# A change to a kernel

A Trainium2 kernel in Tile for eight cores. Each change is traced through the code before it is run; then its result is given, and at the end why.

## The inputs

From the reference program:

~~~python
kernel_name = 'mk_macaron_d1_jaxref_r8_a8f6b9'
_drawn_inputs = setup_float32
def setup_float32(seed: int=0):
    np.random.seed(seed)
    _w = jnp.asarray
    def _L0_attn_setup():
        import jax, jax.numpy as jnp
        import numpy as np
        B, L = (2, 512)
        D_MODEL, D_INNER, D_STATE, D_CONV, DT_RANK = (128, 256, 16, 4, 64)
        EPS = 1e-05
        key = jax.random.key(0)
        ks = jax.random.split(key, 8)
        s = lambda k, shape, scale=0.02: jax.random.normal(k, shape, jnp.float32) * scale
        A_init = jnp.tile(jnp.arange(1, D_STATE + 1, dtype=jnp.float32), (D_INNER, 1))
        return {'x': jax.random.normal(ks[0], (B, L, D_MODEL), jnp.float32), 'W_in': s(ks[1], (D_MODEL, 2 * D_INNER)), 'conv_w': s(ks[2], (D_INNER, D_CONV), 0.2), 'conv_b': jnp.zeros((D_INNER,), jnp.float32), 'W_x': s(ks[3], (D_INNER, DT_RANK + 2 * D_STATE)), 'W_dt': s(ks[4], (DT_RANK, D_INNER), 0.1), 'b_dt': jnp.full((D_INNER,), -4.6, jnp.float32), 'A_log': jnp.log(A_init), 'D_skip': jnp.ones((D_INNER,), jnp.float32), 'W_out': s(ks[5], (D_INNER, D_MODEL)), 'ln_g': jnp.ones((D_MODEL,), jnp.float32), 'ln_b': jnp.zeros((D_MODEL,), jnp.float32)}
    _L0_attn_in = _L0_attn_setup()
    def _L0_ffn_setup():
        import jax, jax.numpy as jnp
        import numpy as np
        B, S, DIM, FFN, E = (4, 256, 128, 512, 8)
        key = jax.random.key(0)
        k0, k1, k2, k3 = jax.random.split(key, 4)
        scale = 0.02
        return {'hidden_states': jax.random.normal(k0, (B, S, DIM), jnp.float32), 'router_w': jax.random.normal(k1, (DIM, E), jnp.float32) * scale, 'router_b': jnp.zeros((E,), jnp.float32), 'w1': jax.random.normal(k2, (E, DIM, 2 * FFN), jnp.float32) * scale, 'w2': jax.random.normal(k3, (E, FFN, DIM), jnp.float32) * scale}
    _L0_ffn_in = _L0_ffn_setup()
    _d = {'L0_attn_x': _L0_attn_in['x'], 'L0_attn_W_in': _L0_attn_in['W_in'], 'L0_attn_conv_w': _L0_attn_in['conv_w'], 'L0_attn_conv_b': _L0_attn_in['conv_b'], 'L0_attn_W_x': _L0_attn_in['W_x'], 'L0_attn_W_dt': _L0_attn_in['W_dt'], 'L0_attn_b_dt': _L0_attn_in['b_dt'], 'L0_attn_A_log': _L0_attn_in['A_log'], 'L0_attn_D_skip': _L0_attn_in['D_skip'], 'L0_attn_W_out': _L0_attn_in['W_out'], 'L0_attn_ln_g': _L0_attn_in['ln_g'], 'L0_attn_ln_b': _L0_attn_in['ln_b'], 'L0_ffn_router_w': _L0_ffn_in['router_w'], 'L0_ffn_router_b': _L0_ffn_in['router_b'], 'L0_ffn_w1': _L0_ffn_in['w1'], 'L0_ffn_w2': _L0_ffn_in['w2']}
    _x0 = _d['L0_attn_x']
    _d['L0_attn_x'] = jax.random.normal(jax.random.fold_in(jax.random.key(0), 1), (2, 1024, 128), dtype=_x0.dtype)
    del _x0
    return _d
def setup_float32(seed=0):
    import zlib
    import numpy as np
    out = dict(_drawn_inputs(seed))
    spreads = {'L0_attn_conv_b': (0.0, 0.1),
     'L0_attn_b_dt': (-4.599999904632568, 0.6),
     'L0_attn_D_skip': (1.0, 0.2),
     'L0_attn_ln_g': (1.0, 0.2),
     'L0_attn_ln_b': (0.0, 0.1),
     'L0_ffn_router_b': (0.0, 0.8)}
    factors = {'L0_attn_W_x': 8.0,
     'L0_attn_W_dt': 8.0,
     'L0_attn_A_log': 8.0,
     'L0_ffn_router_w': 8.0,
     'L0_ffn_w1': 8.0,
     'L0_ffn_w2': 8.0}
    for name, (base, spread) in spreads.items():
        noise = np.random.default_rng([zlib.crc32(name.encode()), seed]).standard_normal(out[name].shape)
        drawn = base * np.exp(spread * noise) if base else spread * noise
        out[name] = jnp.asarray(drawn.astype(out[name].dtype))
    for name, factor in factors.items():
        out[name] = (out[name] * factor).astype(out[name].dtype)
    return out
def setup_inputs():
    return {k: jnp.asarray(v).astype(jnp.bfloat16) for k, v in setup_float32(0).items()}
~~~

## The kernel

This version passes the check below.

~~~python
import concourse.bass as bass
from concourse import mybir
from concourse.libnrt import (
    PhysicalAddress,
    get_dma_mask_from_physical,
    logical_to_physical_core_id,
)
from concourse.kernels.custom_comms.operand import DstId, remote_transfer
F32 = mybir.dt.float32
F16 = mybir.dt.float16
BF = mybir.dt.bfloat16
U32 = mybir.dt.uint32
I32 = mybir.dt.int32
ACTF = mybir.ActivationFunctionType
ALU = mybir.AluOpType
POOL = mybir.EngineType.Pool
PEE = mybir.EngineType.PE
P = 128
T = 256
NE = 8
S = 16
SH = 8
BL = 64
NOV = 3
NB = NE + NOV
SLOTS = NB * BL
NG = NE // 2 + NOV
ENG = 16
RM = 12582912.0
ACTE = mybir.EngineType.Activation
DVEE = mybir.EngineType.DVE
def input_shard_spec():
    return {
        "L0_attn_x": ("core_a", ("core_b", "hbm"), None),
        "L0_attn_A_log": (("core_b", "hbm"), None),
    }
def phys_of(arm, rank):
    base = arm.logical - arm.logical % 8
    return logical_to_physical_core_id(base + rank, arm.node_id_4, trn_type="TRN2")
def engines(ps, pds, per):
    taken, out = 0, []
    for pd in pds:
        free = get_dma_mask_from_physical(ps, pd) & ~taken
        mine = [e for e in range(ENG) if free >> e & 1][:per]
        assert len(mine) == per
        m = sum(1 << e for e in mine)
        taken |= m
        out.append(m)
    return out
def send(tcc, arm, moves, sem, per):
    ps = arm.pa.phys
    pds = [phys_of(arm, r) for r, _, _ in moves]
    masks = engines(ps, pds, per)
    tr = []
    for (r, src, dst), pd, m in zip(moves, pds, masks):
        pa = PhysicalAddress.from_phys(pd)
        tr.append(
            remote_transfer(
                dst_ids=[DstId(rid=pa.rid, pnc=pa.pnc)],
                dma_engine_mask=m,
                remote_sem=sem.sem,
                src=src,
                dst=dst,
            )
        )
    tcc.remote_dma_fused(tr)
def kernel(tc, ins, outs):
    nc = tc.nc
    with (
        tc.tile_pool(name="sb", bufs=1) as sb,
        tc.tile_pool(name="rot", bufs=3) as rot,
        tc.tile_pool(name="dr", bufs=1, space=bass.MemoryType.DRAM) as dr,
        tc.manual_schedule(engines={ACTE, POOL, PEE, DVEE}),
    ):
        build(tc, nc, ins, outs, sb, rot, dr)
def build(tc, nc, ins, outs, sb, rot, dr):
    V, A, G, PE, SP = nc.vector, nc.scalar, nc.gpsimd, nc.tensor, nc.sync
    full = lambda t: t[tuple(slice(None) for _ in t.shape)]
    g = lambda k: full(ins["L0_attn_" + k])
    r = lambda k: full(ins["L0_ffn_" + k])
    out = full(outs[0])
    def st(name, shape, dt=F16):
        return sb.tile(shape, dt, name=name)
    def psum(name):
        return tc.tile_pool(name=name, bufs=1, space=bass.MemoryType.PSUM)
    def mm(o, l, x, a=True, z=True):
        PE.matmul(o, lhsT=l, rhs=x, start=a, stop=z)
    LNEXP = "natural_log_exp_and_others"
    x_sb = st("x_sb", [P, 2, P], BF)
    SP.dma_start(out=x_sb[:], in_=g("x")[0].rearrange("(p j) d -> p j d", j=2))
    rw = st("rw", [P, NE], BF)
    A.dma_start(out=rw[:], in_=r("router_w"))
    rb = st("rb", [P, NE], BF)
    A.dma_start(out=rb[:], in_=r("router_b").partition_broadcast(P))
    A.preload_act_table_set(LNEXP)
    w1 = st("w1", [P, NE, 1024], BF)
    w2 = st("w2", [P, NE, 4, P], BF)
    for e in range(0, NE, 2):
        SP.dma_start(out=w1[:, e:e + 2, :], in_=r("w1")[e:e + 2].rearrange("e p f -> p e f"))
    for e in range(0, NE, 2):
        SP.dma_start(out=w2[:, e:e + 2], in_=r("w2")[e:e + 2].rearrange("e (p k) d -> p e k d", k=4))
    w_in = st("w_in", [P, 512], BF)
    SP.dma_start(out=w_in[:], in_=g("W_in"))
    cw = st("cw", [P, 256, 4], BF)
    SP.dma_start(out=cw[:], in_=g("conv_w").partition_broadcast(P))
    w_x = st("w_x", [P, 2, 96], BF)
    SP.dma_start(out=w_x[:], in_=g("W_x").rearrange("(h p) c -> p h c", p=P))
    w_dt = st("w_dt", [64, 256], BF)
    SP.dma_start(out=w_dt[:], in_=g("W_dt"))
    a_log = st("a_log", [P, SH], BF)
    for hf in range(2):
        SP.dma_start(out=a_log[hf * 64:(hf + 1) * 64, :], in_=g("A_log")[:, hf * SH:(hf + 1) * SH])
    w_out = st("w_out", [P, 2, P], BF)
    SP.dma_start(out=w_out[:], in_=g("W_out").rearrange("(h p) c -> p h c", p=P))
    vecs = st("vecs", [2, 3, P], BF)
    for i, k in enumerate(("conv_b", "b_dt", "D_skip")):
        SP.dma_start(out=vecs[:, i, :], in_=g(k).rearrange("(h p) -> h p", p=P))
    ln_g = st("ln_g", [P, P], BF)
    SP.dma_start(out=ln_g[:], in_=g("ln_g").partition_broadcast(P))
    ln_b = st("ln_b", [P, P], BF)
    SP.dma_start(out=ln_b[:], in_=g("ln_b").partition_broadcast(P))
    imprecise = dict(allow_small_or_imprecise_dtypes=True)
    ones16 = st("ones16", [P, P])
    V.memset(ones16[:], 1.0)
    fill = st("fill", [P, 256])
    V.memset(fill[:], 0.0)
    eps = st("eps", [P, 1], F32)
    V.memset(eps[:], 1e-5)
    nrm8 = st("nrm8", [P, NE], F32)
    V.memset(nrm8[:], -RM)
    id16 = st("id16", [P, P])
    G.affine_select(out=id16[:], in_=ones16[:], pattern=[[-1, P]], compare_op=ALU.is_equal,
                    fill=0.0, base=0, channel_multiplier=1)
    dconst = st("dconst", [P, NE], F32)
    G.iota(dconst[:], pattern=[[-BL, NE]], base=NE * BL - BL, channel_multiplier=0, **imprecise)
    V.tensor_scalar(dconst[:], dconst[:], BL * RM, None, ALU.add)
    U16 = st("U16", [P, P])
    G.affine_select(out=U16[:], in_=ones16[:], pattern=[[1, P]], compare_op=ALU.is_gt,
                    fill=0.0, base=0, channel_multiplier=-1)
    iota8 = st("iota8", [P, NE], U32)
    G.iota(iota8[:], pattern=[[1, NE]], base=0, channel_multiplier=0)
    e64 = st("e64", [P, 2, NE])
    G.iota(e64[:, 0, :], pattern=[[BL, NE]], base=0, channel_multiplier=0, **imprecise)
    G.memset(e64[:, 1, :], -BL / 2)
    G.affine_select(out=e64[:], in_=e64[:], pattern=[[0, 2], [0, NE]], compare_op=ALU.is_equal,
                    fill=0.0, base=0, channel_multiplier=1)
    iotaS = st("iotaS", [P, SLOTS])
    G.iota(iotaS[:], pattern=[[1, SLOTS]], base=0, channel_multiplier=0, **imprecise)
    iota3 = st("iota3", [1, NOV], F32)
    G.iota(iota3[:], pattern=[[1, NOV]], base=0, channel_multiplier=0, **imprecise)
    slotp = st("slotp", [P, NG], F32)
    G.iota(slotp[:, 0:4], pattern=[[P, 4]], base=0, channel_multiplier=1, **imprecise)
    G.iota(slotp[:, 4:NG], pattern=[[BL, NOV]], base=NE * BL, channel_multiplier=1, **imprecise)
    ysb = st("ysb", [P, NG, P])
    V.memset(ysb[:, 4:NG, :], 0.0)
    rcs = st("rcs", [P, 1, NE], F32)
    halo = st("halo", [2, 2, 2, P])
    dtA = st("dtA", [P, 4, T], F32)
    UA = st("UA", [P, 4, 2, 64])
    BA = st("BA", [P, 4, 2, S])
    CA = dr.tile([S, 4, T], F16, name="CA")
    Y = st("Y", [P, 2, T])
    fin = st("fin", [P, 8, 2, P], BF)
    V.memset(halo[:], 0.0)
    V.memset(fin[:], 0.0)
    def warm(us, tile_):
        for _ in range(int(us * 3.5)):
            mm(tile_[:, 0:256], ones16[:], fill[:])
    def rstd(mv, tag, sd=False):
        rs = rot.tile([P, 2, 2], F32, name="rs" + tag)
        A.activation(rs[:, 0, :], mv[:, :, 1], ACTF.Ln, bias=eps[:])
        if sd:
            A.activation(rs[:, 1, :], rs[:, 0, :], ACTF.Exp, scale=0.5)
        A.activation(rs[:, 0, :], rs[:, 0, :], ACTF.Exp, scale=-0.5)
        return rs[:, 0, :], rs[:, 1, :]
    def stats(src, tag, mid=(None, None)):
        sb_ = rot.tile([P, 2, 6], F32, name="st" + tag)
        mv = rot.tile([P, 2, 2], F32, name="mv" + tag)
        for j in range(2):
            V.bn_stats(sb_[:, j, :], src(j))
            if mid[j]:
                mid[j]()
        for j in range(2):
            V.bn_aggr(mv[:, j, :], sb_[:, j, :])
        return mv
    def ffn(*args, **kw):
        with psum("psf") as ps:
            ffn_body(ps, *args, **kw)
    def ffn_body(ps, parts, src, res, dst, tag, xdt, mid=(None, None)):
        def bank():
            return ps.tile([P, 512], F32, name="q" + tag, bufs=6)
        def acc():
            return ps.tile([P, 512], F32, name="acc" + tag, bufs=2)
        first = tag == "1"
        np_ = len(parts)
        xT = rot.tile([P, np_, T], xdt, name="xT" + tag, bufs=1)
        pts = [bank() for _ in parts]
        warm(1.6 if first else 1.4, pts[0])
        if first:
            pr = acc()
            mm(pr[:, 0:NE], ones16[:], rw[:])
        mv = stats(src, "f", mid)
        for part, pt in zip(parts, pts):
            for j in range(2):
                mm(pt[:, j * P:(j + 1) * P], part[:, j, :], id16[:])
        for i in range(np_ - 1):
            A.copy(xT[:, i, :], pts[i][:, 0:T])
        rs, sd = rstd(mv, "f", True)
        if first:
            V.tensor_copy(rcs[:, 0, :], pr[:, 0:NE])
        kk = rot.tile([P, 2, NE], F32, name="kk")
        kb = rot.tile([P, 2, NE], F32, name="kb")
        V.tensor_tensor(out=kk[:], in0=rcs[:].to_broadcast([P, 2, NE]), in1=mv[:, :, 0:1].to_broadcast([P, 2, NE]), op=ALU.mult)
        V.tensor_copy(xT[:, np_ - 1, :], pts[-1][:, 0:T])
        V.tensor_tensor(out=kb[:], in0=rb[:].unsqueeze(1).to_broadcast([P, 2, NE]), in1=sd.unsqueeze(2).to_broadcast([P, 2, NE]), op=ALU.mult)
        V.tensor_tensor(out=kk[:], in0=kb[:], in1=kk[:], op=ALU.subtract)
        pl = acc()
        warm(0.3, pl)
        for j in range(2):
            for i in range(np_):
                mm(pl[:, j * NE:(j + 1) * NE], xT[:, i, j * P:(j + 1) * P], rw[:], i == 0, i == np_ - 1)
        lg = rot.tile([P, 2, NE], F32, name="lg")
        V.tensor_tensor(out=lg[:], in0=pl[:, 0:2 * NE].rearrange("p (j e) -> p j e", j=2), in1=kk[:], op=ALU.add)
        mx = rot.tile([P, 2, 8], F32, name="mx")
        mi = rot.tile([P, 2, 8], U32, name="mi")
        oh = rot.tile([P, 2, NE], F16, name="oh")
        for j in range(2):
            V.max(mx[:, j, :], lg[:, j, :])
        for j in range(2):
            V.max_index(mi[:, j, :], mx[:, j, :], lg[:, j, :])
        V.tensor_tensor(out=oh[:], in0=iota8[:].unsqueeze(1).to_broadcast([P, 2, NE]),
                        in1=mi[:, :, 0:1].to_broadcast([P, 2, NE]), op=ALU.is_equal)
        pk = acc()
        cs = pk[:, 0:2 * NE].rearrange("p (j e) -> p j e", j=2)
        cq = pk[:, 2 * NE:4 * NE].rearrange("p (j e) -> p j e", j=2)
        cnt = pk[:, 4 * NE:5 * NE]
        warm(0.8, pk)
        mm(cnt, ones16[:], e64[:, 1, :], True, False)
        mm(cnt, ones16[:], oh[:, 0, :], False, False)
        mm(cnt, ones16[:], oh[:, 1, :], False, True)
        for tgt, base in ((cs, False), (cq, True)):
            for j in range(2):
                if base:
                    mm(tgt[:, j, :], ones16[:], e64[:, 0, :], True, False)
                if j:
                    mm(tgt[:, j, :], ones16[:], oh[:, 0, :], not base, False)
                mm(tgt[:, j, :], U16[:], oh[:, j, :], not base and not j, True)
        nmr = rot.tile([P, 2], F32, name="nmr")
        nmx = rot.tile([P, 2], F32, name="nmx")
        V.scalar_tensor_tensor(out=nmr[:], in0=mv[:, :, 0], scalar=-1.0, in1=rs, op0=ALU.mult, op1=ALU.mult)
        V.scalar_tensor_tensor(out=nmx[:], in0=mx[:, :, 0], scalar=-1.0, in1=rs, op0=ALU.mult, op1=ALU.mult)
        xn = rot.tile([P, 2, P], F16, name="xn")
        for j in range(2):
            A.activation(xn[:, j, :], src(j), ACTF.Identity, bias=nmr[:, j:j + 1], scale=rs[:, j:j + 1])
        ex = rot.tile([P, 2, NE], F32, name="ex")
        sm = rot.tile([P, 2], F32, name="sm")
        mp = rot.tile([P, 2], F32, name="mp")
        for j in range(2):
            A.activation(ex[:, j, :], lg[:, j, :], ACTF.Exp, bias=nmx[:, j:j + 1], scale=rs[:, j:j + 1], accum_out=sm[:, j:j + 1])
        A.preload_act_table_set("silu_and_others")
        ov = rot.tile([P, NE], F32, name="ov")
        inc = rot.tile([P, NE], F32, name="inc")
        dd = rot.tile([P, NE], F32, name="dd")
        V.tensor_scalar(ov[:], cnt, (1.0 - 1e-3) / BL, RM, ALU.mult, ALU.add)
        V.tensor_tensor_scan(out=inc[:], data0=nrm8[:], data1=ov[:], initial=0.0, op0=ALU.add, op1=ALU.add)
        V.scalar_tensor_tensor(out=dd[:], in0=ov[:], scalar=float(-BL), in1=dconst[:], op0=ALU.mult, op1=ALU.add)
        V.scalar_tensor_tensor(out=dd[:], in0=inc[:], scalar=float(BL), in1=dd[:], op0=ALU.mult, op1=ALU.add)
        gq = rot.tile([P, 2, NE], F32, name="gq")
        V.scalar_tensor_tensor(out=gq[:], in0=cs, scalar=float(BL), in1=dd[:].unsqueeze(1).to_broadcast([P, 2, NE]),
                               op0=ALU.is_ge, op1=ALU.mult)
        V.tensor_tensor(out=gq[:], in0=cq, in1=gq[:], op=ALU.add)
        V.tensor_tensor(out=gq[:], in0=gq[:], in1=oh[:], op=ALU.mult)
        pos = rot.tile([P, 2], F32, name="pos")
        V.reduce_sum(pos[:], gq[:], axis=mybir.AxisListType.X)
        OH = rot.tile([P, 2, SLOTS], F16, name="OH", bufs=1)
        cuts = ((0, 256), (256, SLOTS))
        for lo, hi in cuts:
            for j in range(2):
                V.tensor_scalar(OH[:, j, lo:hi], iotaS[:, lo:hi], pos[:, j:j + 1], None, ALU.is_equal)
        p16 = rot.tile([P, 2], F16, name="p16")
        A.copy(p16[:], pos[:])
        xs = rot.tile([P, SLOTS], F16, name="xs", bufs=1)
        ga, gb = bank(), bank()
        warm(1.3, ga)
        for gx, (lo, hi) in zip((ga, gb), cuts):
            for j in range(2):
                mm(gx[:, 0:hi - lo], xn[:, j, :], OH[:, j, lo:hi], j == 0, j == 1)
        V.tensor_copy(xs[:, 0:256], ga[:, 0:256])
        A.copy(xs[:, 256:], gb[:, 0:SLOTS - 256])
        eq = rot.tile([1, NOV, NE], F32, name="eq")
        V.tensor_tensor(out=eq[:], in0=inc[0:1, :].unsqueeze(1).to_broadcast([1, NOV, NE]),
                        in1=iota3[:].unsqueeze(2).to_broadcast([1, NOV, NE]), op=ALU.is_le)
        ef = rot.tile([1, NOV], F32, name="ef")
        V.reduce_sum(ef[:], eq[:], axis=mybir.AxisListType.X)
        ei = rot.tile([1, NOV], I32, name="ei")
        V.tensor_scalar(ei[:], ef[:], float(NE - 1), None, ALU.min)
        V.reciprocal(mp[:], sm[:])
        V.tensor_scalar(mp[:], mp[:], 0.5, None, ALU.mult)
        ppb = acc()
        for j in range(2):
            mm(ppb[:, j * P:(j + 1) * P], p16[:, j:j + 1].to_broadcast([P, P]), id16[:])
        posb = rot.tile([P, T], F16, name="posb")
        A.copy(posb[:], ppb[:, 0:T])
        OT = rot.tile([P, NG, T], F16, name="OT", bufs=1)
        for q in range(4):
            G.tensor_scalar(OT[:, q, :], posb[:], slotp[:, q:q + 1], None, ALU.is_equal)
        ot_left = [4, 5, 6]
        ev = []
        def w1_of(b, half, k):
            if b < NE:
                w = w1[:, b, half * 512:(half + 1) * 512]
            else:
                w = w1[:, bass.ds(ev[b - NE], 1), half * 512:(half + 1) * 512].rearrange("p a f -> p (a f)")
            return w.rearrange("p (m k) -> p k m", k=4)[:, k, :]
        def w2_of(b, k):
            if b < NE:
                return w2[:, b, k, :]
            return w2[:, bass.ds(ev[b - NE], 1), k, :].rearrange("p a d -> p (a d)")
        hh = rot.tile([P, NB, 4, BL], F16, name="hh", bufs=1)
        def up(step):
            qs = [bank(), bank()]
            n = len(step) * 256
            for half in range(2):
                for i, b in enumerate(step):
                    for k in range(4):
                        c = (4 * i + k) * BL
                        yield lambda c=c, b=b, half=half, k=k: mm(
                            qs[half][:, c:c + BL], w1_of(b, half, k), xs[:, b * BL:(b + 1) * BL])
            def evac():
                sa = rot.tile([P, 512], F16, name="sa")
                A.activation(sa[:, 0:n], qs[0][:, 0:n], ACTF.Silu)
                b0 = step[0]
                V.tensor_tensor(out=hh[:, b0:b0 + len(step)].rearrange("p b k t -> p (b k t)"), in0=qs[1][:, 0:n],
                                in1=sa[:, 0:n], op=ALU.mult)
                if ot_left:
                    q = ot_left.pop(0)
                    V.tensor_scalar(OT[:, q, :], posb[:], slotp[:, q:q + 1], None, ALU.is_equal)
            yield evac
        def run(gen):
            for f in gen:
                f()
        def mix(main, side, every):
            n = 0
            for f in main:
                f()
                n += 1
                if n % every == 0:
                    f2 = next(side, None)
                    if f2 is not None:
                        f2()
        def chain(*steps):
            for s_ in steps:
                yield from up(s_)
        side = chain((8, 9), (10,))
        run(up((0, 1)))
        _, vals = nc.values_load_multi_w_load_instructions(
            ei[:], engines=[PEE], min_val=0, max_val=NE - 1,
            skip_runtime_bounds_check_because="clamped to 0..7 above")
        ev.extend(vals)
        for s_ in ((2, 3), (4, 5), (6, 7)):
            mix(up(s_), side, 2)
        run(side)
        A.preload_act_table_set(LNEXP)
        ya, yd_, yc = acc(), acc(), bank()
        def down(blocks):
            for b in blocks:
                if b < 6:
                    o = ya[BL * (b % 2):BL * (b % 2) + BL, b // 2 * P:b // 2 * P + P]
                elif b < NE:
                    o = yc[BL * (b % 2):BL * (b % 2) + BL, 0:P]
                else:
                    o = yd_[0:BL, (b - NE) * P:(b - NE + 1) * P]
                for k in range(4):
                    yield lambda b=b, k=k, o=o: mm(o, hh[:, b, k, :], w2_of(b, k), k == 0, k == 3)
        side = down((8, 9, 10))
        run(down((0, 1, 2, 3)))
        mix(down((4, 5)), side, 2)
        mix(down((6, 7)), side, 2)
        run(side)
        V.tensor_copy(ysb[:, 0:3, :].rearrange("p a b -> p (a b)"), ya[:, 0:384])
        V.tensor_copy(ysb[:, 3, :], yc[:, 0:P])
        A.copy(ysb[0:BL, 4:NG, :].rearrange("p a b -> p (a b)"), yd_[0:BL, 0:NOV * P])
        py = [bank(), bank()]
        for j in range(2):
            for q in range(NG):
                mm(py[j][:, 0:P], OT[:, q, j * P:(j + 1) * P], ysb[:, q, :], q == 0, q == NG - 1)
            V.scalar_tensor_tensor(out=dst(j), in0=py[j][:, 0:P], scalar=mp[:, j:j + 1], in1=res(j),
                                   op0=ALU.mult, op1=ALU.add)
    def mixer(ps):
        def bb():
            return ps.tile([P, 1024], F32, name="bb", bufs=3)
        def acc():
            return ps.tile([P, 512], F32, name="acc", bufs=2)
        pv = acc()
        for i in range(3):
            mm(pv[:, 2 * i:2 * i + 2], vecs[:, i, :], id16[0:2, 0:2])
        cols = st("cols", [P, 3, 2], F32)
        Wk = st("Wk", [P, 4, 256])
        for k in (3, 2, 1, 0):
            G.tensor_tensor(out=Wk[:, k, :], in0=w_in[:, 0:256], in1=cw[:, :, k], op=ALU.mult)
        I2 = st("I2", [P, 64])
        G.tensor_tensor(out=I2[:], in0=id16[:, 0:64], in1=id16[:, 64:128], op=ALU.add)
        Aneg = st("Aneg", [P, SH], F32)
        xn2 = st("xn2", [P, 2, P])
        mvb = stats(lambda j: x1[:, j, :], "b")
        V.tensor_copy(cols[:].rearrange("p a b -> p (a b)"), pv[:, 0:6])
        rsb, _ = rstd(mvb, "b")
        A.activation(Aneg[:], a_log[:], ACTF.Exp)
        A.preload_act_table_set("silu_and_others")
        for j in (1, 0):
            V.tensor_scalar(xn2[:, j, :], x1[:, j, :], mvb[:, j, 0:1], rsb[:, j:j + 1], ALU.subtract, ALU.mult)
        for arm in tc.SwitchCoreId([POOL], n=256):
            rank = arm.logical % 8
            slot = 0 if (rank % 4) != 3 else 1
            send(tcc, arm, [((rank & 4) + ((rank + 1) & 3), xn2[P - 2:P, :, :], halo[:, slot, :, :])], s_halo, 8)
        G.tensor_scalar(Aneg[:], Aneg[:], -1.0, None, ALU.mult)
        tcc.wait_inc(s_halo, 8, acquire=[halo[:]])
        x1b = st("x1b", [P, 2, P], F32)
        for j in range(2):
            G.tensor_tensor(out=x1b[:, j, :], in0=x1[:, j, :], in1=ln_b[:], op=ALU.add)
        pt = bb()
        warm(1.8, pt)
        for j in (1, 0):
            mm(pt[:, j:T:2], xn2[:, j, :], id16[:])
        xT = st("xT", [P, T])
        V.tensor_copy(xT[:], pt[:, 0:T])
        pc = bb()
        warm(0.4, pc)
        for h in range(2):
            for k in (3, 2, 1, 0):
                sft = 3 - k
                mm(pc[:, h * 512 + sft:h * 512 + T], Wk[:, k, h * P:(h + 1) * P], xT[:, 0:T - sft], k == 3, False)
        hT = st("hT", [P, 4])
        ph = acc()
        for j in range(2):
            mm(ph[:, j:4:2], halo[:, 0, j, :], id16[0:2, 0:2])
        V.tensor_copy(hT[:], ph[:, 0:4])
        pz = bb()
        for h in range(2):
            mm(pz[:, h * T:(h + 1) * T], w_in[:, 256 + h * P:256 + (h + 1) * P], xT[:])
        for h in range(2):
            for k in range(3):
                mm(pc[:, h * 512:h * 512 + 3 - k], Wk[:, k, h * P:(h + 1) * P], hT[:, k + 1:4], False, k == 2)
        xc = st("xc", [P, 2, T])
        sz = st("sz", [P, 2, T])
        for h in range(2):
            A.activation(xc[:, h, :], pc[:, h * 512:h * 512 + T], ACTF.Silu, bias=cols[:, 0, h:h + 1])
        A.activation(sz[:].rearrange("p a b -> p (a b)"), pz[:, 0:512], ACTF.Silu)
        A.preload_act_table_set(LNEXP)
        pd = acc()
        for h in range(2):
            mm(pd[0:96, 0:T], w_x[:, h, :], xc[:, h, :], h == 0, h == 1)
        dbl = st("dbl", [96, T])
        V.tensor_copy(dbl[:], pd[0:96, 0:T])
        pB = acc()
        for j in range(2):
            for h in range(2):
                mm(pB[:, j * S:(j + 1) * S], xc[:, h, j * P:(j + 1) * P], w_x[:, h, 64:80], h == 0, h == 1)
        BT = st("BT", [P, 2, S])
        V.tensor_copy(BT[:].rearrange("p a b -> p (a b)"), pB[:, 0:2 * S])
        for arm in tc.SwitchCoreId([POOL], n=256):
            rank = arm.logical % 8
            q, die = rank % 4, rank & 4
            send(tcc, arm, [(die + p, BT[:].rearrange("p j c -> p (j c)"), BA[:, q].rearrange("p j c -> p (j c)"))
                            for p in range(4)], s_b, 4)
            send(tcc, arm, [(die + p, dbl[80:96, :], CA[:, q, :]) for p in range(4)], s_c, 4)
        tcc.wait_inc(s_b, 16, acquire=[BA[:]])
        pdt = bb()
        warm(0.2, pdt)
        for h in range(2):
            mm(pdt[:, h * 512:h * 512 + T], w_dt[:, h * P:(h + 1) * P], dbl[0:64, :])
        xm = st("xm", [P, 2, T], F32)
        lx = st("lx", [P, 2, T], F32)
        dt = st("dt", [P, 2, T], F32)
        u = st("u", [P, 2, T])
        UT = st("UT", [P, 4, 2, 64])
        pu = [acc(), acc()]
        warm(1.5, pu[0])
        for h in range(2):
            V.tensor_scalar(xm[:, h, :], pdt[:, h * 512:h * 512 + T], cols[:, 1, h:h + 1], 30.0, ALU.add, ALU.min)
        for h in range(2):
            A.activation(lx[:, h, :], xm[:, h, :], ACTF.Exp)
            A.activation(lx[:, h, :], lx[:, h, :], ACTF.Ln, bias=1.0)
        yd = st("yd", [P, 2, T])
        def skip(h):
            V.scalar_tensor_tensor(out=yd[:, h, :], in0=xc[:, h, :], scalar=cols[:, 2, h:h + 1], in1=sz[:, h, :],
                                   op0=ALU.mult, op1=ALU.mult)
        skip(0)
        for h in range(2):
            V.scalar_tensor_tensor(out=dt[:, h, :], in0=pdt[:, h * 512:h * 512 + T], scalar=cols[:, 1, h:h + 1],
                                   in1=lx[:, h, :], op0=ALU.add, op1=ALU.max)
            V.tensor_tensor(out=u[:, h, :], in0=dt[:, h, :], in1=xc[:, h, :], op=ALU.mult)
        for h in range(2):
            puv = pu[h][:, 0:256].rearrange("p (q j c) -> p q j c", q=2, j=2)
            for j in range(2):
                mm(puv[:, :, j, :], u[:, h, j * P:(j + 1) * P], id16[:])
            (V.tensor_copy if h else A.copy)(UT[:, 2 * h:2 * h + 2], puv)
        skip(1)
        B8 = BA[:].rearrange("p q j c -> p (q j) c")
        U8 = UA[:].rearrange("p q j c -> p (q j) c")
        Bds = [st(f"Bd{sl}", [P, 8, 2, P]) for sl in range(SH)]
        def make_bd(sl, c):
            G.affine_select(out=Bds[sl][:, 4 * c:4 * c + 4],
                            in_=B8[:, 4 * c:4 * c + 4, sl:sl + SH + 1:SH].unsqueeze(3).to_broadcast([P, 4, 2, P]),
                            pattern=[[0, 4], [0, 2], [-1, P]], compare_op=ALU.is_equal, fill=0.0, base=0,
                            channel_multiplier=1)
        make_bd(0, 0)
        make_bd(0, 1)
        for arm in tc.SwitchCoreId([POOL], n=256):
            rank = arm.logical % 8
            q, die = rank % 4, rank & 4
            for hf in range(2):
                send(tcc, arm, [(die + p, dt[(p % 2) * 64:(p % 2) * 64 + 64, p // 2, :],
                                 dtA[hf * 64:hf * 64 + 64, q, :]) for p in range(4)], s_dt, 4)
        make_bd(1, 0)
        for arm in tc.SwitchCoreId([POOL], n=256):
            rank = arm.logical % 8
            q, die = rank % 4, rank & 4
            send(tcc, arm, [(die + p, UT[:, p].rearrange("p j c -> p (j c)"), UA[:, q].rearrange("p j c -> p (j c)"))
                            for p in range(4)], s_u, 4)
        tcc.wait_inc(s_dt, 32, acquire=[dtA[:]])
        tcc.wait_inc(s_u, 16, acquire=[UA[:]])
        tcc.wait_inc(s_c, 16, acquire=[CA[:]])
        make_bd(1, 1)
        for sl in range(2, SH):
            make_bd(sl, 0)
            make_bd(sl, 1)
        Cb = st("Cb", [P, SH, 4 * T])
        for sl in range(SH):
            for hf in range(2):
                SP.dma_start(out=Cb[hf * 64:(hf + 1) * 64, sl, :],
                             in_=CA[sl + SH * hf, :, :].rearrange("q t -> (q t)").partition_broadcast(64))
        dtf = dtA[:].rearrange("p q t -> p (q t)")
        ys = st("ys", [64, 4, T])
        pbs, dAs, hss, hCs = {}, {}, {}, {}
        on_pool = (2, 3, 4)
        LAST = SH - 1
        def feed(sl):
            pbs[sl] = bb()
            if sl == 0:
                warm(1.0, pbs[0])
            for i in range(8):
                for hf in range(2):
                    mm(pbs[sl][hf * 64:(hf + 1) * 64, i * P:(i + 1) * P], U8[:, i, :], Bds[sl][:, i, hf, :])
        def decay(sl):
            dAs[sl] = rot.tile([P, 4 * T], F16, name="dA")
            A.activation(dAs[sl][:], dtf, ACTF.Exp, scale=Aneg[:, sl:sl + 1])
        def scan(sl, a, z):
            if a == 0:
                hss[sl] = rot.tile([P, 4 * T], F16, name="hs", bufs=7)
                hCs[sl] = rot.tile([P, 4 * T], F16, name="hC", bufs=7)
            V.tensor_tensor_scan(out=hss[sl][:, a:z], data0=dAs[sl][:, a:z], data1=pbs[sl][:, a:z],
                                 initial=0.0 if a == 0 else hss[sl][:, a - 1:a], op0=ALU.mult, op1=ALU.add)
        def times_c(sl, a, z):
            (G if sl in on_pool else V).tensor_tensor(out=hCs[sl][:, a:z], in0=hss[sl][:, a:z], in1=Cb[:, sl, a:z], op=ALU.mult)
        def ysum(sl):
            cuts = [(0, 512), (512, 1024)] if sl < LAST else [(0, 512), (512, 768), (768, 1024)]
            for a, z in cuts:
                c = a // 512
                mm(yacc[c][0:64, a - 512 * c:z - 512 * c], I2[:], hCs[sl][:, a:z], sl == 0, sl == LAST and z % 512 == 0)
        for sl in range(3):
            feed(sl)
            decay(sl)
        yacc = [acc(), acc()]
        scan(0, 0, 1024)
        feed(3)
        decay(3)
        scan(1, 0, 1024)
        feed(4)
        decay(4)
        times_c(0, 0, 1024)
        ysum(0)
        scan(2, 0, 1024)
        feed(5)
        decay(5)
        times_c(1, 0, 1024)
        ysum(1)
        times_c(2, 0, 1024)
        scan(3, 0, 1024)
        feed(6)
        decay(6)
        times_c(3, 0, 1024)
        scan(4, 0, 1024)
        feed(7)
        decay(7)
        times_c(4, 0, 1024)
        ysum(2)
        scan(5, 0, 1024)
        scan(6, 0, 1024)
        times_c(5, 0, 1024)
        ysum(3)
        ysum(5)
        scan(7, 0, 768)
        times_c(6, 0, 1024)
        ysum(4)
        ysum(6)
        times_c(7, 0, 768)
        scan(7, 768, 1024)
        times_c(7, 768, 1024)
        ysum(7)
        A.copy(ys[:, 0:2, :].rearrange("p a b -> p (a b)"), yacc[0][0:64, :])
        V.tensor_copy(ys[:, 2:4, :].rearrange("p a b -> p (a b)"), yacc[1][0:64, :])
        for arm in tc.SwitchCoreId([POOL], n=256):
            rank = arm.logical % 8
            q, die = rank % 4, rank & 4
            send(tcc, arm, [(die + p, ys[:, p, :], Y[(q % 2) * 64:(q % 2) * 64 + 64, q // 2, :]) for p in range(4)], s_y, 4)
        tcc.wait_inc(s_y, 16, acquire=[Y[:]])
        yg = st("yg", [P, 2, T])
        po = bb()
        warm(1.6, po)
        for j in range(2):
            for h in range(2):
                mm(po[:, j * 512:j * 512 + P], yd[:, h, j:T:2], w_out[:, h, :], h == 0, False)
        for h in range(2):
            V.tensor_tensor(out=yg[:, h, :], in0=Y[:, h, :], in1=sz[:, h, :], op=ALU.mult)
        for h in range(2):
            for j in range(2):
                mm(po[:, j * 512:j * 512 + P], yg[:, h, j:T:2], w_out[:, h, :], False, h == 1)
        mvc = stats(lambda j: po[:, j * 512:j * 512 + P], "c")
        rsc, _ = rstd(mvc, "c")
        an = st("an", [P, 2, P], F32)
        for j in range(2):
            V.scalar_tensor_tensor(out=an[:, j, :], in0=po[:, j * 512:j * 512 + P], scalar=mvc[:, j, 0:1], in1=ln_g[:],
                                   op0=ALU.subtract, op1=ALU.mult)
        for j in range(2):
            V.scalar_tensor_tensor(out=x2[:, j, :], in0=an[:, j, :], scalar=rsc[:, j:j + 1], in1=x1b[:, j, :],
                                   op0=ALU.mult, op1=ALU.add)
            A.copy(xhi[:, j, :], x2[:, j, :])
    def split(j):
        V.tensor_tensor(out=xlo[:, j, :], in0=x2[:, j, :], in1=xhi[:, j, :], op=ALU.subtract)
    x1 = st("x1", [P, 2, P], F32)
    x2 = st("x2", [P, 2, P], F32)
    xhi = st("xhi", [P, 2, P], BF)
    xlo = st("xlo", [P, 2, P])
    with tc.collective(replica_groups=[list(range(8))], sems=7,
                       shared_outs=[halo[:], dtA[:], UA[:], BA[:], CA[:], Y[:], fin[:]]) as tcc:
        s_halo, s_dt, s_u, s_b, s_c, s_y, s_fin = tcc.sems
        ffn([x_sb], lambda j: x_sb[:, j, :], lambda j: x_sb[:, j, :], lambda j: x1[:, j, :], "1", BF)
        with psum("psm") as ps:
            mixer(ps)
        x3 = st("x3", [P, 2, P], BF)
        ffn([xhi, xlo], lambda j: x2[:, j, :], lambda j: x2[:, j, :], lambda j: x3[:, j, :], "2", F16,
            mid=(lambda: split(0), lambda: split(1)))
        for arm in tc.SwitchCoreId([POOL], n=256):
            rank = arm.logical % 8
            if rank:
                send(tcc, arm, [(0, x3[:].rearrange("p a b -> p (a b)"), fin[:, rank].rearrange("p a b -> p (a b)"))], s_fin, 8)
            else:
                tcc.wait_inc(s_fin, 7 * 8, acquire=[fin[:]])
        of = out.rearrange("b (c p j) d -> p (b c) (j d)", c=4, p=P)
        SP.dma_start(out=of[:, 0], in_=x3[:].rearrange("p j d -> p (j d)"))
        SP.dma_start(out=of[:, 1:4], in_=fin[:, 1:4].rearrange("p q j d -> p q (j d)"))
        A.dma_start(out=of[:, 4:8], in_=fin[:, 4:8].rearrange("p q j d -> p q (j d)"))
~~~

## The check

Each version is built for the chip and then run in the instruction-level simulator with its race detector on. The run must end, and the outputs must be finite and agree with the reference within bounds. A version can fail by a data race, a semaphore race, a deadlock, NaN or inf, wrong values, a read of memory that it has not written, or a refusal by the build. The simulator fills memory that was never written with NaN and refuses most reads of bytes that still belong to an earlier tile. Tile gives a tile its slot at its first write; tiles of one tag take their slots in the order in which the code first writes them, while other ready work may be reordered; a deadlock over slots is found when the kernel is built.

## Change 1, to the kernel above

~~~diff
--- before.py
+++ after.py
@@ -26,6 +26,7 @@
 SLOTS = NB * BL
 NG = NE // 2 + NOV
 ENG = 16
+MINE = 1024
 RM = 12582912.0
 ACTE = mybir.EngineType.Activation
 DVEE = mybir.EngineType.DVE
@@ -137,15 +138,19 @@
     U16 = st("U16", [P, P])
     G.affine_select(out=U16[:], in_=ones16[:], pattern=[[1, P]], compare_op=ALU.is_gt,
                     fill=0.0, base=0, channel_multiplier=-1)
+    G.affine_select(out=U16[:], in_=U16[:], pattern=[[1, P]], compare_op=ALU.not_equal,
+                    fill=float(-MINE), base=0, channel_multiplier=-1)
     iota8 = st("iota8", [P, NE], U32)
     G.iota(iota8[:], pattern=[[1, NE]], base=0, channel_multiplier=0)
     e64 = st("e64", [P, 2, NE])
-    G.iota(e64[:, 0, :], pattern=[[BL, NE]], base=0, channel_multiplier=0, **imprecise)
+    G.iota(e64[:, 0, :], pattern=[[BL, NE]], base=MINE, channel_multiplier=0, **imprecise)
     G.memset(e64[:, 1, :], -BL / 2)
     G.affine_select(out=e64[:], in_=e64[:], pattern=[[0, 2], [0, NE]], compare_op=ALU.is_equal,
                     fill=0.0, base=0, channel_multiplier=1)
-    iotaS = st("iotaS", [P, SLOTS])
-    G.iota(iotaS[:], pattern=[[1, SLOTS]], base=0, channel_multiplier=0, **imprecise)
+    iotaB = st("iotaB", [P, BL])
+    G.iota(iotaB[:], pattern=[[1, BL]], base=-MINE, channel_multiplier=0, **imprecise)
+    iotaO = st("iotaO", [P, NOV * BL])
+    G.iota(iotaO[:], pattern=[[1, NOV * BL]], base=NE * BL, channel_multiplier=0, **imprecise)
     iota3 = st("iota3", [1, NOV], F32)
     G.iota(iota3[:], pattern=[[1, NOV]], base=0, channel_multiplier=0, **imprecise)
     slotp = st("slotp", [P, NG], F32)
@@ -164,7 +169,7 @@
     V.memset(halo[:], 0.0)
     V.memset(fin[:], 0.0)
     def warm(us, tile_):
-        for _ in range(int(us * 3.5)):
+        for _ in range(int(us * 4.4)):
             mm(tile_[:, 0:256], ones16[:], fill[:])
     def rstd(mv, tag, sd=False):
         rs = rot.tile([P, 2, 2], F32, name="rs" + tag)
@@ -214,8 +219,14 @@
         V.tensor_copy(xT[:, np_ - 1, :], pts[-1][:, 0:T])
         V.tensor_tensor(out=kb[:], in0=rb[:].unsqueeze(1).to_broadcast([P, 2, NE]), in1=sd.unsqueeze(2).to_broadcast([P, 2, NE]), op=ALU.mult)
         V.tensor_tensor(out=kk[:], in0=kb[:], in1=kk[:], op=ALU.subtract)
+        nmr = rot.tile([P, 2], F32, name="nmr")
+        V.scalar_tensor_tensor(out=nmr[:], in0=mv[:, :, 0], scalar=-1.0, in1=rs, op0=ALU.mult, op1=ALU.mult)
+        xn = rot.tile([P, 2, P], F16, name="xn")
+        for j in range(2):
+            A.activation(xn[:, j, :], src(j), ACTF.Identity, bias=nmr[:, j:j + 1], scale=rs[:, j:j + 1])
+        A.preload_act_table_set("silu_and_others")
         pl = acc()
-        warm(0.3, pl)
+        warm(0.8 if first else 0.3, pl)
         for j in range(2):
             for i in range(np_):
                 mm(pl[:, j * NE:(j + 1) * NE], xT[:, i, j * P:(j + 1) * P], rw[:], i == 0, i == np_ - 1)
@@ -230,81 +241,79 @@
             V.max_index(mi[:, j, :], mx[:, j, :], lg[:, j, :])
         V.tensor_tensor(out=oh[:], in0=iota8[:].unsqueeze(1).to_broadcast([P, 2, NE]),
                         in1=mi[:, :, 0:1].to_broadcast([P, 2, NE]), op=ALU.is_equal)
+        pr_ = bank()
         pk = acc()
-        cs = pk[:, 0:2 * NE].rearrange("p (j e) -> p j e", j=2)
+        cs = pr_[:, 0:2 * NE].rearrange("p (j e) -> p j e", j=2)
         cq = pk[:, 2 * NE:4 * NE].rearrange("p (j e) -> p j e", j=2)
         cnt = pk[:, 4 * NE:5 * NE]
-        warm(0.8, pk)
+        warm(0.7, pk)
+        mm(cs[:, 0, :], U16[:], oh[:, 0, :])
+        mm(cs[:, 1, :], ones16[:], oh[:, 0, :], True, False)
+        mm(cs[:, 1, :], U16[:], oh[:, 1, :], False, True)
         mm(cnt, ones16[:], e64[:, 1, :], True, False)
         mm(cnt, ones16[:], oh[:, 0, :], False, False)
         mm(cnt, ones16[:], oh[:, 1, :], False, True)
-        for tgt, base in ((cs, False), (cq, True)):
+        for j in range(2):
+            mm(cq[:, j, :], ones16[:], e64[:, 0, :], True, False)
+            if j:
+                mm(cq[:, j, :], ones16[:], oh[:, 0, :], False, False)
+            mm(cq[:, j, :], U16[:], oh[:, j, :], False, True)
+        nmx = rot.tile([P, 2], F32, name="nmx")
+        V.scalar_tensor_tensor(out=nmx[:], in0=mx[:, :, 0], scalar=-1.0, in1=rs, op0=ALU.mult, op1=ALU.mult)
+        OH = rot.tile([P, 2, SLOTS], F16, name="OH", bufs=1)
+        def pick(e0, j):
+            V.tensor_tensor(out=OH[:, j, e0 * BL:(e0 + 4) * BL].rearrange("p (e r) -> p e r", r=BL),
+                            in0=cs[:, j, e0:e0 + 4].unsqueeze(2).to_broadcast([P, 4, BL]),
+                            in1=iotaB[:].unsqueeze(1).to_broadcast([P, 4, BL]), op=ALU.is_equal)
+        def gather(t, lo, hi):
             for j in range(2):
-                if base:
-                    mm(tgt[:, j, :], ones16[:], e64[:, 0, :], True, False)
-                if j:
-                    mm(tgt[:, j, :], ones16[:], oh[:, 0, :], not base, False)
-                mm(tgt[:, j, :], U16[:], oh[:, j, :], not base and not j, True)
-        nmr = rot.tile([P, 2], F32, name="nmr")
-        nmx = rot.tile([P, 2], F32, name="nmx")
-        V.scalar_tensor_tensor(out=nmr[:], in0=mv[:, :, 0], scalar=-1.0, in1=rs, op0=ALU.mult, op1=ALU.mult)
-        V.scalar_tensor_tensor(out=nmx[:], in0=mx[:, :, 0], scalar=-1.0, in1=rs, op0=ALU.mult, op1=ALU.mult)
-        xn = rot.tile([P, 2, P], F16, name="xn")
-        for j in range(2):
-            A.activation(xn[:, j, :], src(j), ACTF.Identity, bias=nmr[:, j:j + 1], scale=rs[:, j:j + 1])
-        ex = rot.tile([P, 2, NE], F32, name="ex")
-        sm = rot.tile([P, 2], F32, name="sm")
-        mp = rot.tile([P, 2], F32, name="mp")
-        for j in range(2):
-            A.activation(ex[:, j, :], lg[:, j, :], ACTF.Exp, bias=nmx[:, j:j + 1], scale=rs[:, j:j + 1], accum_out=sm[:, j:j + 1])
-        A.preload_act_table_set("silu_and_others")
+                mm(t[:, 0:hi - lo], xn[:, j, :], OH[:, j, lo:hi], j == 0, j == 1)
         ov = rot.tile([P, NE], F32, name="ov")
         inc = rot.tile([P, NE], F32, name="inc")
         dd = rot.tile([P, NE], F32, name="dd")
+        gq = rot.tile([P, 2, NE], F32, name="gq")
+        pos = rot.tile([P, 2], F32, name="pos")
+        p16 = rot.tile([P, 2], F16, name="p16")
+        eq = rot.tile([1, NOV, NE], F32, name="eq")
+        ef = rot.tile([1, NOV], F32, name="ef")
+        ei = rot.tile([1, NOV], I32, name="ei")
+        xs = rot.tile([P, SLOTS], F16, name="xs", bufs=1)
+        ga, gb, go = bank(), bank(), bank()
+        warm(0.7, ga)
+        pick(0, 0)
+        pick(0, 1)
+        gather(ga, 0, 256)
+        A.copy(xs[:, 0:256], ga[:, 0:256])
         V.tensor_scalar(ov[:], cnt, (1.0 - 1e-3) / BL, RM, ALU.mult, ALU.add)
+        pick(4, 0)
         V.tensor_tensor_scan(out=inc[:], data0=nrm8[:], data1=ov[:], initial=0.0, op0=ALU.add, op1=ALU.add)
+        pick(4, 1)
+        gather(gb, 256, 512)
+        A.copy(xs[:, 256:512], gb[:, 0:256])
         V.scalar_tensor_tensor(out=dd[:], in0=ov[:], scalar=float(-BL), in1=dconst[:], op0=ALU.mult, op1=ALU.add)
+        V.tensor_tensor(out=eq[:], in0=inc[0:1, :].unsqueeze(1).to_broadcast([1, NOV, NE]),
+                        in1=iota3[:].unsqueeze(2).to_broadcast([1, NOV, NE]), op=ALU.is_le)
         V.scalar_tensor_tensor(out=dd[:], in0=inc[:], scalar=float(BL), in1=dd[:], op0=ALU.mult, op1=ALU.add)
-        gq = rot.tile([P, 2, NE], F32, name="gq")
-        V.scalar_tensor_tensor(out=gq[:], in0=cs, scalar=float(BL), in1=dd[:].unsqueeze(1).to_broadcast([P, 2, NE]),
+        V.reduce_sum(ef[:], eq[:], axis=mybir.AxisListType.X)
+        V.scalar_tensor_tensor(out=gq[:], in0=cs, scalar=float(BL - MINE), in1=dd[:].unsqueeze(1).to_broadcast([P, 2, NE]),
                                op0=ALU.is_ge, op1=ALU.mult)
+        V.tensor_scalar(ei[:], ef[:], float(NE - 1), None, ALU.min)
         V.tensor_tensor(out=gq[:], in0=cq, in1=gq[:], op=ALU.add)
         V.tensor_tensor(out=gq[:], in0=gq[:], in1=oh[:], op=ALU.mult)
-        pos = rot.tile([P, 2], F32, name="pos")
         V.reduce_sum(pos[:], gq[:], axis=mybir.AxisListType.X)
-        OH = rot.tile([P, 2, SLOTS], F16, name="OH", bufs=1)
-        cuts = ((0, 256), (256, SLOTS))
-        for lo, hi in cuts:
+        G.tensor_copy(p16[:], pos[:])
+        for j in range(2):
+            V.tensor_scalar(OH[:, j, 512:], iotaO[:], pos[:, j:j + 1], None, ALU.is_equal)
+        OT = rot.tile([P, NG, T], F16, name="OT", bufs=1)
+        posb = rot.tile([P, T], F16, name="posb")
+        ot_left = [4, 5, 6, 3]
+        def back():
+            ppb = acc()
             for j in range(2):
-                V.tensor_scalar(OH[:, j, lo:hi], iotaS[:, lo:hi], pos[:, j:j + 1], None, ALU.is_equal)
-        p16 = rot.tile([P, 2], F16, name="p16")
-        A.copy(p16[:], pos[:])
-        xs = rot.tile([P, SLOTS], F16, name="xs", bufs=1)
-        ga, gb = bank(), bank()
-        warm(1.3, ga)
-        for gx, (lo, hi) in zip((ga, gb), cuts):
-            for j in range(2):
-                mm(gx[:, 0:hi - lo], xn[:, j, :], OH[:, j, lo:hi], j == 0, j == 1)
-        V.tensor_copy(xs[:, 0:256], ga[:, 0:256])
-        A.copy(xs[:, 256:], gb[:, 0:SLOTS - 256])
-        eq = rot.tile([1, NOV, NE], F32, name="eq")
-        V.tensor_tensor(out=eq[:], in0=inc[0:1, :].unsqueeze(1).to_broadcast([1, NOV, NE]),
-                        in1=iota3[:].unsqueeze(2).to_broadcast([1, NOV, NE]), op=ALU.is_le)
-        ef = rot.tile([1, NOV], F32, name="ef")
-        V.reduce_sum(ef[:], eq[:], axis=mybir.AxisListType.X)
-        ei = rot.tile([1, NOV], I32, name="ei")
-        V.tensor_scalar(ei[:], ef[:], float(NE - 1), None, ALU.min)
-        V.reciprocal(mp[:], sm[:])
-        V.tensor_scalar(mp[:], mp[:], 0.5, None, ALU.mult)
-        ppb = acc()
-        for j in range(2):
-            mm(ppb[:, j * P:(j + 1) * P], p16[:, j:j + 1].to_broadcast([P, P]), id16[:])
-        posb = rot.tile([P, T], F16, name="posb")
-        A.copy(posb[:], ppb[:, 0:T])
-        OT = rot.tile([P, NG, T], F16, name="OT", bufs=1)
-        for q in range(4):
-            G.tensor_scalar(OT[:, q, :], posb[:], slotp[:, q:q + 1], None, ALU.is_equal)
-        ot_left = [4, 5, 6]
+                mm(ppb[:, j * P:(j + 1) * P], p16[:, j:j + 1].to_broadcast([P, P]), id16[:])
+            A.copy(posb[:], ppb[:, 0:T])
+            for q in range(3):
+                G.tensor_scalar(OT[:, q, :], posb[:], slotp[:, q:q + 1], None, ALU.is_equal)
         ev = []
         def w1_of(b, half, k):
             if b < NE:
@@ -353,37 +362,50 @@
                 yield from up(s_)
         side = chain((8, 9), (10,))
         run(up((0, 1)))
+        run(up((2, 3)))
+        gather(go, 512, SLOTS)
+        V.tensor_copy(xs[:, 512:], go[:, 0:NOV * BL])
+        back()
         _, vals = nc.values_load_multi_w_load_instructions(
             ei[:], engines=[PEE], min_val=0, max_val=NE - 1,
             skip_runtime_bounds_check_because="clamped to 0..7 above")
         ev.extend(vals)
-        for s_ in ((2, 3), (4, 5), (6, 7)):
+        for s_ in ((4, 5), (6, 7)):
             mix(up(s_), side, 2)
         run(side)
-        A.preload_act_table_set(LNEXP)
-        ya, yd_, yc = acc(), acc(), bank()
+        ya, yd_, yb, yc = acc(), acc(), bank(), bank()
         def down(blocks):
             for b in blocks:
-                if b < 6:
+                if b < 4:
                     o = ya[BL * (b % 2):BL * (b % 2) + BL, b // 2 * P:b // 2 * P + P]
                 elif b < NE:
-                    o = yc[BL * (b % 2):BL * (b % 2) + BL, 0:P]
+                    o = (yb if b < 6 else yc)[BL * (b % 2):BL * (b % 2) + BL, 0:P]
                 else:
                     o = yd_[0:BL, (b - NE) * P:(b - NE + 1) * P]
                 for k in range(4):
                     yield lambda b=b, k=k, o=o: mm(o, hh[:, b, k, :], w2_of(b, k), k == 0, k == 3)
         side = down((8, 9, 10))
         run(down((0, 1, 2, 3)))
+        A.copy(ysb[:, 0:2, :].rearrange("p a b -> p (a b)"), ya[:, 0:256])
+        A.preload_act_table_set(LNEXP)
+        ex = rot.tile([P, 2, NE], F32, name="ex")
+        sm = rot.tile([P, 2], F32, name="sm")
+        mp = rot.tile([P, 2], F32, name="mp")
+        for j in range(2):
+            A.activation(ex[:, j, :], lg[:, j, :], ACTF.Exp, bias=nmx[:, j:j + 1], scale=rs[:, j:j + 1], accum_out=sm[:, j:j + 1])
         mix(down((4, 5)), side, 2)
-        mix(down((6, 7)), side, 2)
+        mix(down((6, 7)), side, 1)
         run(side)
-        V.tensor_copy(ysb[:, 0:3, :].rearrange("p a b -> p (a b)"), ya[:, 0:384])
+        V.tensor_copy(ysb[:, 2, :], yb[:, 0:P])
+        V.tensor_copy(ysb[0:BL, 4:NG, :].rearrange("p a b -> p (a b)"), yd_[0:BL, 0:NOV * P])
         V.tensor_copy(ysb[:, 3, :], yc[:, 0:P])
-        A.copy(ysb[0:BL, 4:NG, :].rearrange("p a b -> p (a b)"), yd_[0:BL, 0:NOV * P])
+        V.reciprocal(mp[:], sm[:])
+        V.tensor_scalar(mp[:], mp[:], 0.5, None, ALU.mult)
         py = [bank(), bank()]
-        for j in range(2):
-            for q in range(NG):
-                mm(py[j][:, 0:P], OT[:, q, j * P:(j + 1) * P], ysb[:, q, :], q == 0, q == NG - 1)
+        order = (0, 1, 2, 4, 5, 6, 3)
+        for j in range(2):
+            for q in order:
+                mm(py[j][:, 0:P], OT[:, q, j * P:(j + 1) * P], ysb[:, q, :], q == order[0], q == order[-1])
             V.scalar_tensor_tensor(out=dst(j), in0=py[j][:, 0:P], scalar=mp[:, j:j + 1], in1=res(j),
                                    op0=ALU.mult, op1=ALU.add)
     def mixer(ps):
~~~

### Trace

1. The hunks in order.
- `MINE = 1024` is a new constant.
- The constants hunk gives `U16` a diagonal of -1024, changes the base of `e64[:, 0, :]` to 1024, and replaces `iotaS` by `iotaB` [P, 64] and `iotaO` [P, 192].
- `warm` repeats `int(us * 4.4)` times.
- `nmr`, `xn` and the silu preload move ahead of `pl`, and the `pl` warm grows for the first FFN.
- The large hunk moves `cs` to a new bank `pr_`, builds `OH` by `pick`, adds the bank `go`, reorders the arithmetic, puts the writers of `posb` and of `OT[:, 0:3]` into `back()`, and extends `ot_left` to `[4, 5, 6, 3]`.
- The last hunk runs `up((0, 1))` and `up((2, 3))` before the `go` gather and `back()`, adds bank `yb`, moves the Exp after the LNEXP preload, and reorders the final sum.

2. Is the diagonal exact? The old `U16[p, m]` is 1 for m > p, and the new select fills m = p with -1024. So `cs[m, e]` is the rank among earlier tokens, less 1024 where token m chose e. A chosen rank 0 gives -1024, rank 63 gives -961, rank 64 gives -960. An expert not chosen gives 0 or more. All are whole numbers that fp16 holds, and the sums are fp32 in PSUM.

3. Does `pick` select rightly? `iotaB` runs from -1024 to -961, so only the chosen expert with rank below 64 matches. `pick(0, j)` covers columns 0 to 255 and `pick(4, j)` covers 256 to 511. It reads one PSUM input (`cs`) and one SBUF input, which agrees with the limit of one PSUM tensor input per VectorE instruction stated in the Trainium skill, "PSUM — Partial Sum Buffer". The output is fp16 in SBUF, so the narrow PSUM write rule is not met.

4. Do the positions agree? `e64[:, 0, :]` survives on partition 0 only, so its matmul adds 1024 + 64e, at most 1472 and exact. `cq` for the chosen expert is 64e + rank, because the diagonal cancels the 1024. The comparison `float(BL - MINE)` is -960, which a chosen rank of 64 meets. Other experts pass it also, but `in1=oh[:], op=ALU.mult` sets them to zero. Overflow positions from 512 to 703 match `iotaO`. The arithmetic is sound.

5. Are the accumulation groups safe? In `pr_`, `cs[:, 0, :]` closes before `cs[:, 1, :]` starts. In `pk`, the `cnt` group closes before `cq` j=0, and that closes before j=1. A start flag clears bits but not data, so finished groups keep their values.

6. Do the PSUM slots cycle? For `acc` in the first FFN the first writes are `pr`, `pl`, `pk`, `ppb`, `ya`, `yd_` in two slots. `ppb` needs `pl`, whose reader `lg` is earlier. `ya` needs `pk`, read earlier by `ov` and `gq`. `yd_` needs `ppb`, read by the `posb` copy. For `q` in the second FFN the first writes are `pts0`, `pts1`, `pr_`, `ga`, `gb`, then the first `qs[0]` as the sixth. The next `qs` tiles reuse the slots of earlier tiles, all with readers earlier in program order. `go` takes its slot only when its gather is issued. No cycle shows here.

7. Who writes `posb` before its first read? The tile is made by `posb = rot.tile([P, T], F16, name="posb")`. Its only writer is `A.copy(posb[:], ppb[:, 0:T])`, now inside `def back():`. The body runs at the single call `back()`, which follows `run(up((0, 1)))`, `run(up((2, 3)))`, the `go` gather and its copy.
The reader is in `evac` inside `up`, which lies between the two hunks and is unchanged. The hunk headers confirm this: the offset after the large hunk is +9, and the next hunk goes from line 353 to 362, so no line between them changed.

8. The loops by hand. `run(up((0, 1)))` executes every yielded function at once: 2 halves × 2 blocks × 4 = 16 matmuls, then `evac`. There `n` is 512; the Silu goes to `sa`, and `hh[:, 0:2]` is written. Then `if ot_left:` holds with `[4, 5, 6, 3]`, so `ot_left.pop(0)` gives 4 and this is issued:
`V.tensor_scalar(OT[:, q, :], posb[:], slotp[:, q:q + 1], None, ALU.is_equal)`
At this point `back()` has not been called. `run(up((2, 3)))` does the same with q = 5. Only afterwards does `back()` issue the copy to `posb`. The evacuations of (4, 5), (6, 7), (8, 9) and (10) come later; the next two to run take 6 and 3, and would be in order.

9. Could another line close this? The DVE is in `manual_schedule(engines={ACTE, POOL, PEE, DVEE})`, so its order is the code's. Dependencies come from accesses in traced order, so the later `A.copy` would be a write after this read, never a producer for it. The first FFN has no earlier `posb` tile of that tag. In the old code the copy stood before `run(up((0, 1)))`, which ordered it; that order was lost in the move. The suspicion stands: `posb` is read before any write, and with no first write it does not even own a slot.

10. The remaining places. `p16` is made by `G.tensor_copy` from SBUF, so GpSimd does not touch PSUM. All four `OT` rows from the evacuations plus rows 0 to 2 make seven, so no row is missing. `ysb` rows 0 to 1 come from `ya`, 2 from `yb`, 3 from `yc`, and 4 to 6 from `yd_` on the lower 64 partitions over the zero fill. `order` names all seven groups once, with matching start and stop. Exp runs after the LNEXP preload and after the last Silu; `lg`, `nmx` and `rs` are still held.

11. Weighing. The only fault found is certain on every schedule and is met in the first FFN: the evacuation of blocks 0 and 1 reads `posb` with no writer before it. If the read went through on filled NaN, `is_equal` would give wrong `OT` rows 4 and 5, but the unwritten read comes first, whether the build or the run reports it. The forecast is a read of memory never written.

Verdict before the run: it reads memory that it has not written, or goes out of bounds (chance of passing: 3 in 100).

### Result

The version read memory that it had not written, or went out of bounds.

~~~text
concourse.bass_interp.WorkerFailure: Worker process crashed during simulation: 1 (exit code 1), 2 (exit code 1), 3 (exit code 1), 4 (exit code 1), 5 (exit code 1), 6 (exit code 1), 7 (exit code 1), 8 (exit code 1)
Worker 1 raised RuntimeError: Attempt to read data for sbuf tensor posb_309 (id: 70) accessed memory that's uninitialized
(The other workers' errors are in this exception's `raised`, and on stderr.)
~~~

## Trying a fix

Steps 7 to 9 found it: posb_309 is posb, which the evacuations of blocks (0, 1) and (2, 3) read before back() writes it. The repair fills ot_left inside back(), after that copy, so early evacuations skip the read and the group order stays.

~~~diff
--- before.py
+++ after.py
@@ -307,5 +307,5 @@
         OT = rot.tile([P, NG, T], F16, name="OT", bufs=1)
         posb = rot.tile([P, T], F16, name="posb")
-        ot_left = [4, 5, 6, 3]
+        ot_left = []
         def back():
             ppb = acc()
@@ -313,4 +313,5 @@
                 mm(ppb[:, j * P:(j + 1) * P], p16[:, j:j + 1].to_broadcast([P, P]), id16[:])
             A.copy(posb[:], ppb[:, 0:T])
+            ot_left.extend((4, 5, 6, 3))
             for q in range(3):
                 G.tensor_scalar(OT[:, q, :], posb[:], slotp[:, q:q + 1], None, ALU.is_equal)
~~~

Every evacuation that reads posb is now issued after its copy. Four evacuations follow back(): (4, 5), (6, 7), (8, 9) and (10), which is exactly enough for rows 4, 5, 6 and 3. GpSimd writes rows 0 to 2. No tile is added and the PSUM order is unchanged. The remaining risk is a second fault in the reordered banks or the new rank arithmetic, which the first fault hid. Chance of passing: 88 in 100.

The patched version passed the check.

The run confirms that the patched version passes as a whole; it was not run on a chip. The patch cures the fault: all four reads of `posb` by the evacuations now follow its copy. It adds no wait beyond that dependence. What it gives up is placement: the rows for 4 and 5 are no longer issued with the first two evacuations. Calling `back()` before `run(up((0, 1)))` would also mend it, but would undo the deferral.

## Why change 1 failed

The rule comes from the check's statement: memory must be written before it is read, and a writer traced later gives an earlier read no data. In the passing kernel before the change, the copy to `posb` stood before `run(up((0, 1)))`, so `if ot_left:` was guard enough.

A chip would be harmed (not run). By the code order, rows 4 and 5 of `OT` would be made by comparing leftover bytes in `posb` with `slotp`. The copy comes later and would be held behind those reads as a write after read, and the final sum uses both rows.

The trace in hindsight. Steps 7 and 8 decided it, and both hold.

Step 9 is false in "with no first write it does not even own a slot": `A.copy(posb[:], ppb[:, 0:T])` in `back()` is a first write, only traced later, and the program was built and reached simulation with `posb_309` as a named SBUF tensor.

The patched version keeps the rank arithmetic and the bank order of the change, and it passed with them.

To carry over. When a tile's writer moves into a helper that is called later, list every reader of the tile, also those that fire through a generator or a worklist such as `ot_left`, and check that none is issued before the write in the helper.
